# A change to a kernel

A Trainium2 kernel in Tile for eight cores. Each change is traced through the code before it is run; then its result is given, and at the end why.

## The inputs

From the reference program:

~~~python
kernel_name = 'mk_seq_preln_d1_jaxref_r4_8b9ab8'
~~~

The reference program's inputs, by name, type and shape, before any split over the cores:

~~~text
L0_attn_x: bfloat16 [2, 1024, 512]
L0_attn_Wq: bfloat16 [512, 64]
L0_attn_Wk: bfloat16 [512, 64]
L0_attn_Wv: bfloat16 [512, 128]
L0_attn_Wo: bfloat16 [128, 512]
L0_attn_Wb: bfloat16 [512, 64]
L0_attn_bb: bfloat16 [64]
L0_attn_Wd: bfloat16 [512, 64]
L0_attn_bd: bfloat16 [64]
L0_ffn_w1: bfloat16 [1408, 512]
L0_ffn_w2: bfloat16 [1408, 512]
L0_ffn_w3: bfloat16 [512, 1408]
~~~

## The kernel

This version passes the check below.

~~~python
import numpy as np
import ml_dtypes
from concourse import mybir
import concourse.bass as bass
from concourse.libnrt import PhysicalAddress, get_dma_mask_from_physical, logical_to_physical_core_id
A = mybir.AluOpType
F = mybir.ActivationFunctionType
ET = mybir.EngineType
BF = mybir.dt.bfloat16
F32 = mybir.dt.float32
F16 = mybir.dt.float16
I16 = mybir.dt.int16
U16 = mybir.dt.uint16
ALL8 = ("core_a", "core_b", "hbm")
EPS_LN = 1e-5
EPS_Q = 1e-8
NW = 1408 * 512
LEV = [64, 32, 16, 8, 4]
NLEV = len(LEV)
NCOL = 9
def input_shard_spec():
    return {
        "L0_attn_x": ("core_a", ("core_b", "hbm"), None),
        "L0_ffn_w1": (ALL8, None),
        "L0_ffn_w2": (ALL8, None),
        "L0_ffn_w3": (ALL8, None),
    }
def _tables():
    C = 128
    r = np.arange(C)[:, None]
    t = np.arange(C)[None, :]
    M = np.zeros((C, NCOL + 1, C), np.float32)
    M[:, 0] = -1.0 * (r <= t)
    for i, b in enumerate(LEV):
        mid = t // (2 * b) * 2 * b + b
        M[:, 1 + i] = -1.0 * np.where(t < mid, (r > t) & (r < mid), (r >= mid) & (r <= t))
    for j in range(3):
        M[:, 6 + j] = -1.0 * ((r <= t) & (r > 4 * (t // 4) + j))
    M[:, 9] = -1.0 * (r > t)
    mask = np.zeros((C, 3, C), np.float32)
    s = np.arange(C)[:, None]
    mask[:, 0] = (s // 4 == t // 4) & (s <= t)
    for i, b in ((1, 4), (2, 8)):
        mask[:, i] = (s // (2 * b) == t // (2 * b)) & (s % (2 * b) < b) & (t % (2 * b) >= b)
    return M.reshape(C, -1), mask.reshape(C, -1)
def kernel(tc, ins, outs):
    nc = tc.nc
    out = outs[0]
    G8 = [list(range(8))]
    x = ins["L0_attn_x"]
    M_np, mask_np = _tables()
    mt_d = nc.inline_tensor(M_np.astype(np.float16), name="mt")
    mk_d = nc.inline_tensor(mask_np.astype(np.float16), name="mk")
    id_d = nc.inline_tensor(np.eye(128, dtype=np.float32).astype(ml_dtypes.bfloat16), name="ident")
    cm_np = np.zeros((8, 128, 5), np.float32)
    for c in range(8):
        m = [1.0 if j < c % 4 else 0.0 for j in range(3)]
        cm_np[c, :] = [1 - m[1], 1 - m[2], m[0], m[1], m[2]]
    cm_d = nc.inline_tensor(cm_np, name="coremask")
    v, s, pe, gp, sy = nc.vector, nc.scalar, nc.tensor, nc.gpsimd, nc.sync
    with tc.sbuf_pool(name="sb", bufs=1) as sb, tc.psum_pool(name="ps", bufs=1) as ps:
        def T(shape, dt, name):
            return sb.tile(shape, dt, name=name)
        def P(tag, shape=None, dt=F32, name=None):
            return ps.tile(shape or [128, 512], dt, name=name or tag, tag=tag)
        MP = [(0, 2), (2, 6), (6, 11)]
        KP = [(0, 6), (6, 11)]
        gall = T([128, 8, 4], F32, "gall")
        sall = T([128, 8, 130], BF, "sall")
        w12all = [T([128, 8, (b - a) * 128], BF, f"w12all{i}") for i, (a, b) in enumerate(MP)]
        w3all = [T([128, 8, (b - a) * 64], BF, f"w3all{i}") for i, (a, b) in enumerate(KP)]
        land = [T([128, 8, 512], BF, "land0"), T([128, 8, 256], BF, "land1"), T([128, 8, 256], BF, "land2")]
        shared = [gall, sall] + w12all + w3all + land
        with tc.collective(replica_groups=G8, shared_outs=[t[:] for t in shared], sems=13) as cc, \
                tc.manual_schedule(engines={ET.PE, ET.Activation, ET.DVE, ET.SP, ET.Pool}):
            sem = iter(cc.sems)
            def bcast(dst, src):
                h = next(sem)
                inc = cc.remote_dma_broadcast_einops(dst[:], src, remote_sem=h, repeat="R p f -> S p R f")
                cc.wait_inc(h, inc, acquire=[dst[:]])
            s.preload_act_table_set("natural_log_exp_and_others")
            x_sb = T([128, 2, 512], BF, "x_sb")
            W3 = T([128, 3, 4, 64], BF, "W3")
            Wv = T([128, 4, 128], BF, "Wv")
            Wq = T([128, 4, 64], BF, "Wq")
            stage = T([128, 4, 64], BF, "stage_wb")
            v4 = lambda nm: ins[nm][:, :].rearrange("(p a) k -> p a k", a=4)
            w12 = [T([88, 2, 512], BF, f"w{i}s") for i in (1, 2)]
            w3s = T([64, 1408], BF, "w3s")
            Mt = T([128, 1280], F16, "Mt")
            mk = T([128, 384], F16, "mk")
            wo = T([128, 512], BF, "wo")
            cm = T([128, 5], F32, "cm")
            ident = T([128, 128], BF, "ident_sb")
            brow = T([128, 128], BF, "brow")
            bst = T([1, 64], BF, "bst")
            bdc = T([128, 1], BF, "bdc")
            top = T([128, 128], BF, "top")
            sy.dma_start(out=x_sb[:, 0, :], in_=x[0, 0:128, :])
            sy.dma_start(out=stage[:], in_=v4("L0_attn_Wb"))
            sy.dma_start(out=x_sb[:, 1, :], in_=x[0, 128:256, :])
            sy.dma_start(out=W3[:, 1], in_=v4("L0_attn_Wd"))
            sy.dma_start(out=W3[:, 2], in_=v4("L0_attn_Wk"))
            for i, nm in enumerate(("L0_ffn_w1", "L0_ffn_w2")):
                sy.dma_start(out=w12[i][:], in_=ins[nm][:, :].rearrange("(j p) d -> p j d", j=2))
            sy.dma_start(out=Wv[:], in_=v4("L0_attn_Wv"))
            sy.dma_start(out=w3s[:], in_=ins["L0_ffn_w3"][:, :])
            sy.dma_start(out=Mt[:], in_=mt_d[:, :])
            sy.dma_start(out=Wq[:], in_=v4("L0_attn_Wq"))
            sy.dma_start(out=wo[:], in_=ins["L0_attn_Wo"][:, :])
            pid_sp = sy.partition_id()
            sy.dma_start(out=cm[:], in_=cm_d[bass.ds(pid_sp, 1), :, :].rearrange("o p f -> (o p) f"))
            gp.dma_start(out=ident[:], in_=id_d[:, :])
            gp.dma_start(out=bst[:], in_=ins["L0_attn_bb"][:].rearrange("(o k) -> o k", o=1))
            gp.memset(brow[:], 0.0)
            gp.dma_start(out=brow[0:1, 64:128], in_=ins["L0_attn_bd"][:].rearrange("(o k) -> o k", o=1))
            gp.memset(top[:], 0.0)
            gp.memset(top[0:1, :], 1.0)
            ones = T([128, 128], BF, "ones")
            gp.memset(ones[:], 1.0)
            onesf = T([128, 128], F32, "onesf")
            gp.memset(onesf[:], 1.0)
            neg = T([128, 128], F16, "neg")
            gp.memset(neg[:], -1.0)
            gp.tensor_scalar(out=brow[0:1, 0:64], in0=bst[:], scalar1=-1.0, scalar2=None, op0=A.mult)
            gp.dma_start(out=mk[:], in_=mk_d[:, :])
            for c in range(2):
                gp.dma_start(out=bdc[c * 64:(c + 1) * 64, :], in_=ins["L0_attn_bd"][:].rearrange("(k o) -> k o", o=1))
            kz = T([128, 516], BF, "kz")
            gp.memset(kz[:], 0.0)
            tl = T([128, 2], F32, "tl")
            gp.memset(tl[:], 1.0)
            bdf = T([128, 1], F32, "bdf")
            gp.tensor_copy(bdf[:], bdc[:])
            dmy = T([128, 128], BF, "dmy")
            v.memset(dmy[:], 0.0)
            epst = T([128, 1], F32, "epst")
            v.memset(epst[:], EPS_LN)
            gpart = T([128, 4], F32, "gpart")
            v.memset(gpart[:], 0.0)
            s_send = T([128, 130], BF, "s_send")
            v.memset(s_send[:, 128:130], 0.0)
            pid_v = v.partition_id()
            base_v = (pid_v // 4) * 4
            s.activation(W3[:, 0], stage[:], F.Copy, scale=-1.0)
            def fill(dst, n):
                for _ in range(n):
                    pe.matmul(dst[:, 0:128], lhsT=dmy[:], rhs=dmy[:], start=True, stop=True)
            fill(P("b4", name="DM"), 37)
            def stats(src, tag):
                st = T([128, 6], F32, "st" + tag)
                v.bn_stats(st[:], src)
                mv = T([128, 2], F32, "mv" + tag)
                return lambda: (v.bn_aggr(mv[:], st[:]), mv)[1]
            def rstd(mv, tag):
                lv = T([128, 1], F32, "lv" + tag)
                s.activation(lv[:], mv[:, 1:2], F.Ln, bias=epst[:])
                rs = T([128, 1], F32, "rs" + tag)
                s.activation(rs[:], lv[:], F.Exp, scale=-0.5)
                return rs
            xT = T([128, 4, 256], BF, "xT")
            hx = T([128, 2, 512], BF, "hx")
            tpx = [P("b3", [128, 4, 128], BF, "tpx0"), P("b7", [128, 4, 128], BF, "tpx1")]
            TM = [P(f"b{c}", name=f"TM{c}") for c in range(2)]
            KM = P("b4", name="KM")
            V = P("b2", name="V")
            def xpose(c):
                for a in range(4):
                    pe.transpose(tpx[c][:, a, :], hx[:, c, :].rearrange("p (d a) -> p a d", a=4)[:, a, :], ident[:])
            def proj(c):
                cs = slice(c * 128, (c + 1) * 128)
                for a in range(4):
                    pe.matmul(TM[c][:, 0:192], lhsT=xT[:, a, cs], rhs=W3[:, :, a, :], start=(a == 0), stop=False)
                pe.matmul(TM[c][:, 0:128], lhsT=top[:], rhs=brow[:], start=False, stop=True)
            def projv(c):
                cs = slice(c * 128, (c + 1) * 128)
                for a in range(4):
                    pe.matmul(V[:, c * 128:(c + 1) * 128], lhsT=xT[:, a, cs], rhs=Wv[:, a, :], start=(a == 0), stop=(a == 3))
            def projk(c, g, w):
                cs = slice(c * 128, (c + 1) * 128)
                o = (KM if g else V)[c * 64:(c + 1) * 64, g * 128:(g + 1) * 128]
                for a in range(4):
                    pe.matmul(o, lhsT=w[:, a, :], rhs=xT[:, a, cs], start=(a == 0), stop=(a == 3))
            def apply(dst, src, mv, rs):
                v.tensor_scalar(out=dst, in0=src, scalar1=mv[:, 0:1], scalar2=rs[:], op0=A.subtract, op1=A.mult)
            ab = T([88, 2, 1024], BF, "ab")
            ab3 = T([64, 1408], BF, "ab3")
            def absw(dst, src):
                v.tensor_scalar(out=dst.bitcast(U16), in0=src.bitcast(U16), scalar1=0x7FFF, scalar2=None, op0=A.bitwise_and)
            raw12 = T([128, 1408], BF, "raw12")
            tpw = {}
            def wpose(i, mm=(0, 11)):
                if i < 2:
                    tp = tpw[i] = P(f"b{5 + i}", [128, 4, 176], BF, f"tpw{i}")
                    for k in range(4):
                        for j in range(2):
                            pe.transpose(tp[:, k, j * 88:(j + 1) * 88], w12[i][:, j, k * 128:(k + 1) * 128], ident[0:88, 0:88])
                else:
                    if 2 not in tpw:
                        tpw[2] = P("b6", [128, 11, 64], BF, "tpw3")
                    tp = tpw[2]
                    for m in range(*mm):
                        pe.transpose(tp[:, m, :], w3s[:, m:1408:11], ident[0:64, 0:64])
            def wevac(i, p, f):
                a, b = MP[p]
                o = raw12[:, a * 128:b * 128].rearrange("p (q m w k) -> p w k q m", q=16, w=2, k=4)[:, i]
                f(o, tpw[i][:].rearrange("p k (q m) -> p k q m", m=11)[:, :, :, a:b])
            e = T([128, 2, 128], F32, "e")
            u = T([128, 2, 128], F32, "u")
            l = T([128, 2, 128], F32, "l")
            L = T([128, 2, 64], F16, "L")
            Lf = L[:].rearrange("p c k -> p (c k)")
            dtm = T([128, 2, 64], F32, "dtm")
            dk = T([128, 2, 64], F32, "dk")
            vsb = T([128, 2, 128], BF, "vsb")
            ek = T([128, 128], F32, "ek")
            uk = T([128, 128], F32, "uk")
            lk = T([128, 128], F32, "lk")
            def sp_u(dst, src):
                v.tensor_scalar(out=dst, in0=src, scalar1=1e18, scalar2=1.0, op0=A.min, op1=A.add)
            def sp_L(c):
                v.scalar_tensor_tensor(out=L[:, c], in0=TM[c][:, 0:64], scalar=6.0e4, in1=l[:, c, 0:64], op0=A.min, op1=A.max)
            def sp_d(c):
                v.tensor_tensor(out=dtm[:, c], in0=TM[c][:, 64:128], in1=l[:, c, 64:128], op=A.max)
            f0 = stats(x_sb[:, 0], "a0")
            mv0 = f0()
            f1 = stats(x_sb[:, 1], "a1")
            rs0 = rstd(mv0, "a0")
            mv1 = f1()
            rs1 = rstd(mv1, "a1")
            xc = T([128, 2, 512], BF, "xc")
            def centre(c, mv):
                v.tensor_scalar(out=xc[:, c], in0=x_sb[:, c], scalar1=mv[:, 0:1], scalar2=None, op0=A.subtract)
            apply(hx[:, 0], x_sb[:, 0], mv0, rs0)
            centre(0, mv0)
            xpose(0)
            wpose(0)
            apply(hx[:, 1], x_sb[:, 1], mv1, rs1)
            xpose(1)
            wpose(1)
            absw(ab[:, 0], w12[0][:].rearrange("p j d -> p (j d)"))
            s.copy(xT[:, :, 0:128], tpx[0][:])
            absw(ab[:, 1], w12[1][:].rearrange("p j d -> p (j d)"))
            GP = P("b3", name="GP")
            def magsum(i):
                src, n, k1 = (ab[:, i], 88, 8) if i < 2 else (ab3, 64, 11)
                for k in range(k1):
                    pe.matmul(GP[:, i:i + 1], lhsT=src[:, k * 128:(k + 1) * 128], rhs=ones[0:n, 0:1], start=(k == 0), stop=(k == k1 - 1))
            v.tensor_copy(xT[:, :, 128:256], tpx[1][:])
            proj(0)
            proj(1)
            for p in range(3):
                wevac(0, p, s.copy)
            wevac(1, 0, s.copy)
            absw(ab3[:], w3s[:])
            centre(1, mv1)
            s.activation(e[:, 0], TM[0][:, 0:128], F.Exp)
            s.activation(e[:, 1], TM[1][:, 0:128], F.Exp)
            projv(0)
            projv(1)
            sp_u(u[:, 0], e[:, 0])
            s.activation(l[:, 0], u[:, 0], F.Ln)
            sp_u(u[:, 1], e[:, 1])
            s.activation(l[:, 1], u[:, 1], F.Ln)
            for c in range(2):
                projk(c, 2, W3[:, 1])
            sp_L(0)
            sp_L(1)
            s.copy(vsb[:], V[:, 0:256].rearrange("p (c d) -> p c d", c=2))
            magsum(0)
            magsum(1)
            sp_d(0)
            sp_d(1)
            s.activation(ek[:], KM[:, 256:384], F.Exp, bias=bdf[:])
            wevac(1, 1, s.copy)
            for c in range(2):
                v.tensor_tensor(out=dk[:, c], in0=TM[c][:, 128:192], in1=dtm[:, c], op=A.mult)
            sfx = Mt[:, 1152:1280]
            SU = P("b7", name="SU")
            pe.matmul(SU[:, 64:128], lhsT=sfx, rhs=L[:, 1, :], start=True, stop=True)
            pe.matmul(SU[:, 128:192], lhsT=sfx, rhs=L[:, 0, :], start=True, stop=True)
            pe.matmul(SU[:, 0:64], lhsT=sfx, rhs=L[:, 0, :], start=True, stop=False)
            pe.matmul(SU[:, 0:64], lhsT=neg[:], rhs=L[:, 1, :], start=False, stop=True)
            for h in range(2):
                hs = slice(h * 64, h * 64 + 64)
                pe.matmul(SU[hs, 192:193], lhsT=L[:, 0, :], rhs=neg[:, 0:1], start=True, stop=False)
                pe.matmul(SU[hs, 192:193], lhsT=L[:, 1, :], rhs=neg[:, 0:1], start=False, stop=True)
            pe.matmul(SU[64:128, 193:194], lhsT=L[:, 0, :], rhs=neg[:, 0:1], start=True, stop=True)
            magsum(2)
            sp_u(uk[:], ek[:])
            v.tensor_copy(gpart[:, 0:3], GP[:, 0:3])
            bcast(gall, gpart[:])
            es = T([128, 192], F32, "es")
            s.activation(es[:], SU[:, 0:192], F.Exp)
            s.activation(s_send[:, 128:129], SU[:, 192:193], F.Exp)
            s.activation(tl[64:128, 0:1], SU[64:128, 193:194], F.Exp)
            s.activation(lk[:], uk[:], F.Ln)
            wevac(1, 2, s.copy)
            for c in range(2):
                projk(c, 1, W3[:, 2])
            DA = P("b5", name="DA")
            pe.matmul(DA[:], lhsT=Lf, rhs=Mt[:, 512:1024], start=True, stop=True)
            ks = T([128, 192], BF, "ks")
            v.tensor_tensor(out=ks[:, 0:128], in0=es[:, 0:128], in1=dk[:].rearrange("p c k -> p (c k)"), op=A.mult)
            v.tensor_tensor(out=ks[:, 128:192], in0=es[:, 128:192], in1=dk[:, 0], op=A.mult)
            dkm = T([128, 128], F32, "dkm")
            dkb = T([128, 128], BF, "dkb")
            v.scalar_tensor_tensor(out=dkm[:], in0=KM[:, 256:384], scalar=bdf[:], in1=lk[:], op0=A.add, op1=A.max)
            E = T([128, NCOL, 128], BF, "E")
            Ef = E[:].rearrange("p n t -> p (n t)")
            s.activation(Ef[:, 512:1024], DA[:], F.Exp)
            wom = T([128, 1], F32, "wom")
            woj = T([128, 512], BF, "woj")
            woc = T([128, 512], BF, "woc")
            s.activation(woj[:], wo[:], F.Copy, scale=1.0 / 512, accum_out=wom[:])
            ST = P("b1", name="ST")
            for h in range(2):
                hs = slice(h * 64, h * 64 + 64)
                for c in range(2):
                    pe.matmul(ST[hs, 0:128], lhsT=ks[:, c * 64:(c + 1) * 64], rhs=vsb[:, c, :], start=(c == 0), stop=(c == 1))
            pe.matmul(ST[64:128, 128:256], lhsT=ks[:, 128:192], rhs=vsb[:, 0, :], start=True, stop=True)
            for c in range(2):
                projk(c, 0, Wq)
            GD = P("b7", name="GD")
            GA = GD[:, 0:32]
            pe.matmul(GA, lhsT=onesf[:], rhs=gall[:].rearrange("p r f -> p (r f)"), start=True, stop=True)
            pe.matmul(GD[:, 128:256], lhsT=Lf, rhs=Mt[:, 1024:1152], start=True, stop=True)
            DB = P("b0", name="DB")
            pe.matmul(DB[:], lhsT=Lf, rhs=Mt[:, 0:512], start=True, stop=True)
            qb = T([128, 128], BF, "qb")
            s.copy(qb[:], V[:, 0:128])
            v.tensor_copy(s_send[:, 0:128], ST[:, 0:128])
            bcast(sall, s_send[:])
            v.tensor_tensor(out=dkb[:], in0=KM[:, 128:256], in1=dkm[:], op=A.mult)
            wpose(2)
            gam = T([128, 4], F32, "gam")
            inv = T([128, 4], F32, "inv")
            v.tensor_reduce(out=gam[:], in_=GA.rearrange("p (r f) -> p f r", r=8), axis=mybir.AxisListType.X, op=A.add)
            v.tensor_copy(kz[:].rearrange("p (j s) -> p j s", s=129)[:, :, 0:128:4], dkb[:].rearrange("p (t j) -> p j t", j=4))
            s.activation(Ef[:, 1024:1152], GD[:, 128:256], F.Exp)
            s.activation(Ef[:, 0:512], DB[:], F.Exp)
            raw3 = T([128, 704], BF, "raw3")
            SC, OT, Y = {}, {}, {}
            for c in range(2):
                SC[c] = P("b3" if c else "b5", name=f"SC{c}")
            Q = T([128, NCOL, 128], BF, "Q")
            K = T([128, NLEV, 128], BF, "K")
            def qmul(a, b):
                v.tensor_tensor(out=Q[:, a:b], in0=E[:, a:b], in1=qb[:].unsqueeze(1).to_broadcast([128, b - a, 128]), op=A.mult)
            def kmul(a, b):
                v.tensor_tensor(out=K[:, a:b], in0=E[:, 1 + a:1 + b], in1=dkb[:].unsqueeze(1).to_broadcast([128, b - a, 128]), op=A.mult)
            cp = T([128, 3], F32, "cp")
            gp.tensor_scalar(out=cp[:], in0=cm[:, 2:5], scalar1=tl[:, 0:1], scalar2=None, op0=A.mult)
            v.tensor_scalar(out=inv[:], in0=gam[:], scalar1=1.0 / NW, scalar2=EPS_Q, op0=A.mult, op1=A.add)
            gp.tensor_tensor(out=Q[:, 8], in0=E[:, 8], in1=qb[:], op=A.mult)
            qmul(4, 8)
            v.reciprocal(inv[:], inv[:])
            kmul(3, 5)
            qmul(1, 4)
            gp.tensor_tensor(out=Q[:, 0], in0=E[:, 0], in1=qb[:], op=A.mult)
            kmul(0, 3)
            q12 = T([128, 176, 2, 4], I16, "q12")
            q3 = T([128, 704], I16, "q3")
            s12 = T([128, 1408], BF, "s12")
            s3 = T([128, 704], BF, "s3")
            r12 = raw12[:].rearrange("p (i w k) -> p i w k", w=2, k=4)
            q12f = q12[:].rearrange("p i w k -> p (i w k)")
            am = T([128, 2, 512], BF, "am")
            def score_a():
                for j in range(4):
                    for c in range(2):
                        rows = slice(c * 64, (c + 1) * 64)
                        rhs = qb[rows, :] if j == 3 else Q[rows, 6 + j, :]
                        pe.matmul(SC[c][:, 0:128], lhsT=kz[rows, j * 128:(j + 1) * 128], rhs=rhs, start=(j == 0), stop=(j == 3))
                for i, li in ((1, 4), (2, 3)):
                    for c in range(2):
                        rows = slice(c * 64, (c + 1) * 64)
                        pe.matmul(SC[c][:, i * 128:(i + 1) * 128], lhsT=K[rows, li, :], rhs=Q[rows, 1 + li, :], start=True, stop=True)
            def score_b(c):
                rows = slice(c * 64, (c + 1) * 64)
                S = SC[c]
                for li in range(3):
                    b = LEV[li]
                    for p0 in range(0, 128, 2 * b):
                        pe.matmul(S[p0:p0 + b, 384 + p0 + b:384 + p0 + 2 * b], lhsT=K[rows, li, p0:p0 + b], rhs=Q[rows, 1 + li, p0 + b:p0 + 2 * b], start=True, stop=True)
            def attend(c, lo, hi):
                o = OT[c][:, 0:128]
                for i in range(lo, hi):
                    pe.matmul(o, lhsT=vsb[:, c, :], rhs=am[:, c, i * 128:(i + 1) * 128], start=(i == 0), stop=False)
            Qw = T([128, 3, 128], BF, "Qw")
            def incoming(c):
                rows = slice(c * 64, (c + 1) * 64)
                o = OT[c][:, 0:128]
                for j in (2, 1, 0):
                    pe.matmul(o, lhsT=Sl[rows, j, :], rhs=Qw[rows, j], start=False, stop=(j == 0))
            oT = T([128, 256], BF, "oT")
            yT = T([128, 2, 4, 128], BF, "yT")
            sq = T([128, 2, 4, 128], BF, "sq")
            rb = T([128, 2, 128], F32, "rb")
            rl = T([128, 2, 128], F32, "rl")
            x2T = T([128, 2, 4, 128], BF, "x2T")
            ysb = T([128, 2, 512], F32, "ysb")
            YT, SS = {}, {}
            def centred_x(c, h):
                b = (("b5", "b6") if c else ("b4", "b1"))[h]
                YT.setdefault(c, {})[h] = P(b, [128, 2, 128], F32, f"YT{c}{b}")
                for a in (2 * h, 2 * h + 1):
                    pe.matmul(YT[c][a // 2][:, a % 2], lhsT=xc[:, c, a * 128:(a + 1) * 128], rhs=ident[:], start=(a % 2 == 0), stop=False)
            def centred_o(c):
                for a in range(4):
                    pe.matmul(YT[c][a // 2][:, a % 2], lhsT=woc[:, a * 128:(a + 1) * 128], rhs=oT[:, c * 128:(c + 1) * 128], start=False, stop=(a % 2 == 1))
            def sq_out(c, h):
                s.activation(sq[:, c, 2 * h:2 * h + 2], YT[c][h][:], F.Square)
                v.tensor_copy(yT[:, c, 2 - 2 * h:4 - 2 * h], YT[c][1 - h][:])
            def sumsq(c):
                SS[c] = P("b3", [128, 128], F32, f"SS{c}")
                for a in range(4):
                    pe.matmul(SS[c][:], lhsT=ones[:], rhs=sq[:, c, a], start=(a == 0), stop=(a == 3))
            def rstd_y(c):
                s.activation(rl[:, c], SS[c][:], F.Ln, scale=1.0 / 512, bias=epst[:])
                s.activation(rb[:, c], rl[:, c], F.Exp, scale=-0.5)
            def scale_y(c):
                v.tensor_tensor(out=x2T[:, c], in0=yT[:, c], in1=rb[:, c].unsqueeze(1).to_broadcast([128, 4, 128]), op=A.mult)
            def rows_x(c):
                Y[c] = P("b7", name=f"Y{c}")
                pe.matmul(Y[c][:], lhsT=ident[:], rhs=x_sb[:, c, :], start=True, stop=False)
            def rows_o(c):
                pe.matmul(Y[c][:], lhsT=oT[:, c * 128:(c + 1) * 128], rhs=wo[:], start=False, stop=True)
            def quant_v(p):
                a, b = MP[p][0] * 16, MP[p][1] * 16
                for w in range(2):
                    v.tensor_scalar(out=q12[:, a:b, w, :], in0=r12[:, a:b, w, :], scalar1=inv[:, w:w + 1], scalar2=1.0, op0=A.mult, op1=A.min)
                quant_b(p)
            def quant_a(p):
                a, b = MP[p][0] * 16, MP[p][1] * 16
                for w in range(2):
                    s.activation(q12[:, a:b, w, :], r12[:, a:b, w, :], F.Copy, scale=inv[:, w:w + 1])
            def quant_b(p):
                a, b = MP[p][0] * 128, MP[p][1] * 128
                v.tensor_scalar(out=s12[:, a:b], in0=q12f[:, a:b], scalar1=1.0, scalar2=-1.0, op0=A.min, op1=A.max)
                bcast(w12all[p], s12[:, a:b])
            quant_a(0)
            S0 = T([128, 128], BF, "S0")
            s.copy(S0[64:128], ST[64:128, 128:256])
            s.copy(raw3[:], tpw[2][:].rearrange("p m h -> p (m h)"))
            for c in range(2):
                fill(SC[c][:, 384:512], 1)
            score_a()
            rows_x(0)
            score_b(0)
            score_b(1)
            centred_x(0, 0)
            centred_x(0, 1)
            tt = T([128, 2], F32, "tt")
            cw = T([128, 2], F32, "cw")
            Sl = T([128, 3, 128], BF, "Sl")
            quant_b(0)
            v.tensor_tensor(out=tt[:], in0=sall[:, bass.ds(base_v + 1, 2), 128], in1=cm[:, 0:2], op=A.max)
            gp.tensor_scalar(out=cw[:], in0=cp[:, 0:2], scalar1=tt[:, 1:2], scalar2=None, op0=A.mult)
            gp.tensor_scalar(out=Qw[:, 0], in0=Q[:, 0], scalar1=cw[:, 0:1], scalar2=tt[:, 0:1], op0=A.mult, op1=A.mult)
            s.activation(Qw[:, 2], Q[:, 0], F.Copy, scale=cp[:, 2:3])
            v.tensor_tensor(out=am[:, 0, 0:384], in0=SC[0][:, 0:384], in1=mk[:], op=A.mult)
            s.copy(am[:, 0, 384:512], SC[0][:, 384:512])
            s.activation(Qw[:, 1], Q[:, 0], F.Copy, scale=cw[:, 1:2])
            v.tensor_copy(Sl[:], sall[:, bass.ds(base_v, 3), 0:128])
            v.tensor_tensor(out=am[:, 1, 0:384], in0=SC[1][:, 0:384], in1=mk[:], op=A.mult)
            s.copy(am[:, 1, 384:512], SC[1][:, 384:512])
            v.tensor_scalar(out=woc[:], in0=wo[:], scalar1=wom[:], scalar2=None, op0=A.subtract)
            OT[0] = P("b2", name="OT0")
            attend(0, 0, 4)
            centred_x(1, 1)
            incoming(0)
            OT[1] = P("b0", name="OT1")
            attend(1, 0, 4)
            s.copy(oT[:, 0:128], OT[0][:, 0:128])
            quant_v(1)
            centred_o(0)
            pe.matmul(OT[1][:, 0:128], lhsT=S0[64:128], rhs=Q[64:128, 0, :], start=False, stop=False)
            incoming(1)
            centred_x(1, 0)
            sq_out(0, 0)
            s.copy(oT[:, 128:256], OT[1][:, 0:128])
            sq_out(0, 1)
            quant_v(2)
            v.tensor_scalar(out=q3[:], in0=raw3[:], scalar1=inv[:, 2:3], scalar2=1.0, op0=A.mult, op1=A.min)
            rows_o(0)
            sumsq(0)
            rstd_y(0)
            centred_o(1)
            sq_out(1, 0)
            sq_out(1, 1)
            scale_y(0)
            hid = T([128, 2, 11, 128], BF, "hid")
            GR = [(0, 2), (2, 4), (4, 6), (6, 8), (8, 10), (10, 11)]
            XB = [4, 1, 5, 6, 2]
            xn = [0]
            def up(c, g, raw=False):
                m0, m1 = GR[g]
                n = m1 - m0
                X = P(f"b{XB[xn[0] % 5]}", [128, 2, 2, 128], F32, f"X{c}_{g}")
                xn[0] += 1
                for w in range(2):
                    for m in range(m0, m1):
                        pi = [i for i, (a, b) in enumerate(MP) if a <= m < b][0]
                        st8 = (MP[pi][1] - MP[pi][0]) * 8
                        wv = w12all[pi][:].rearrange("p r f -> p (r f)").rearrange("p (c s) -> p s c", s=st8)
                        for k in range(4):
                            pe.matmul(X[:, w, m - m0, :], lhsT=wv[:, (m - MP[pi][0]) * 8 + w * 4 + k, :], rhs=(yT if raw else x2T)[:, c, k, :], start=(k == 0), stop=(k == 3))
                return X
            def gate(c, g, X, raw=False):
                m0, m1 = GR[g]
                n = m1 - m0
                sg = sb.tile([128, 2, 128], F32, name="sg", tag="sg", bufs=3)
                s.activation(sg[:, 0:n], X[:, 0, 0:n], F.Sigmoid)
                (gp if raw else v).tensor_tensor(out=hid[:, c, m0:m1, :], in0=X[:, 1, 0:n], in1=sg[:, 0:n], op=A.mult)
            def scaled(c, X):
                Xs = sb.tile([128, 2, 2, 128], F32, name="Xs", tag="Xs", bufs=4)
                v.tensor_tensor(out=Xs[:], in0=X[:], in1=rb[:, c].unsqueeze(1).unsqueeze(1).to_broadcast([128, 2, 2, 128]), op=A.mult)
                return Xs
            def down(c, d0, d1, m0=0, m1=11):
                for m in range(m0, m1):
                    pi = [i for i, (a, b) in enumerate(KP) if a <= m < b][0]
                    wv = w3all[pi][:].rearrange("p r (m d) -> p m r d", d=64)
                    pe.matmul(Z[c, d0][:, d0 * 64:d1 * 64], lhsT=hid[:, c, m, :], rhs=wv[:, m - KP[pi][0], d0:d1], start=(m == 0), stop=(m == 10))
            def settle(c, d0, d1):
                v.tensor_tensor(out=zsb[:, c, d0:d1], in0=Z[c, d0 // 64][:, d0:d1], in1=ysb[:, c, d0:d1], op=A.add)
            zsb = T([128, 2, 512], BF, "zsb")
            Z = {}
            X = up(0, 0, True)
            sumsq(1)
            rstd_y(1)
            s.preload_act_table_set("sigmoid_and_others")
            s.copy(ysb[:, 0], Y[0][:])
            Xs = [scaled(0, X)]
            v.tensor_scalar(out=s3[:], in0=q3[:], scalar1=-1.0, scalar2=None, op0=A.max)
            for i in range(len(KP)):
                bcast(w3all[i], s3[:, KP[i][0] * 64:KP[i][1] * 64])
            X = up(1, 0, True)
            Xs.append(scaled(1, X))
            scale_y(1)
            gate(0, 0, Xs[0], True)
            gate(1, 0, Xs[1], True)
            for c, g in ((0, 1), (0, 2), (1, 1), (0, 3), (0, 4), (0, 5)):
                gate(c, g, up(c, g))
                if (c, g) == (1, 1):
                    Y[1] = P("b0", name="Y1")
                    pe.matmul(Y[1][:], lhsT=oT[:, 128:256], rhs=wo[:], start=True, stop=True)
                    v.tensor_tensor(out=ysb[:, 1], in0=Y[1][:], in1=x_sb[:, 1], op=A.add)
            Z[0, 0] = P("b3", name="Z0")
            down(0, 0, 8)
            settle(0, 0, 512)
            for g in range(2, 6):
                gate(1, g, up(1, g))
            pieces = [(0, 0, 512, 1), (1, 0, 256, 2), (1, 256, 512, 2)]
            for i, b in enumerate(("b0", "b7", "b3", "b2")):
                Z[1, 2 * i] = P(b, name=f"Z1{i}")
            down(1, 0, 2, 0, 8)
            down(1, 2, 4, 0, 4)
            down(1, 0, 2, 8, 11)
            settle(1, 0, 128)
            down(1, 2, 4, 4, 11)
            settle(1, 128, 256)
            for i in (2, 3):
                down(1, 2 * i, 2 * i + 2)
                settle(1, 128 * i, 128 * i + 128)
            psem = list(sem)[:6]
            ov = out[:, :, :].rearrange("b t d -> (b t) d").rearrange("(r c p) d -> c p r d", c=2, p=128)
            for arm in tc.SwitchCoreId([ET.Pool, ET.SP], n=128):
                r = arm.logical % 8
                phys = [logical_to_physical_core_id(arm.logical - r + q, arm.node_id_4, trn_type="TRN2") for q in range(8)]
                masks = [get_dma_mask_from_physical(p, phys[0]) for p in phys]
                pa = PhysicalAddress.from_phys(phys[0], node_id=arm.node_id_4)
                for i, (c, d0, d1, n) in enumerate(pieces):
                    w = (d1 - d0) // n
                    for p in range(0, d1 - d0 if r else 0, w):
                        cc.remote_dma(land[i][:, r, p:p + w], zsb[:, c, d0 + p:d0 + p + w], remote_sem=psem[2 * i + (r >= 4)], pid=pa.pnc, routing_id=pa.rid, dma_engine_mask=masks[r])
                    if not r:
                        sy.dma_start(out=ov[c][:, 0, d0:d1], in_=zsb[:, c, d0:d1])
                        for h, (a, b) in enumerate(((1, 4), (4, 8))):
                            cc.wait_inc(psem[2 * i + h], n * sum(bin(masks[q]).count("1") for q in range(a, b)), acquire=[land[i][:, a:b]])
                            sy.dma_start(out=ov[c][:, a:b, d0:d1], in_=land[i][:, a:b])
~~~

## The check

Each version is built for the chip and then run in the instruction-level simulator with its race detector on. The run must end, and the outputs must be finite and agree with the reference within bounds. A version can fail by a data race, a semaphore race, a deadlock, NaN or inf, wrong values, a read of memory that it has not written, or a refusal by the build. The simulator fills memory that was never written with NaN and refuses most reads of bytes that still belong to an earlier tile. Tile gives a tile its slot at its first write; tiles of one tag take their slots in the order in which the code first writes them, while other ready work may be reordered; a deadlock over slots is found when the kernel is built.

## Change 1, to the kernel above

~~~diff
--- before.py
+++ after.py
@@ -343,6 +343,7 @@
             SC, OT, Y = {}, {}, {}
             for c in range(2):
                 SC[c] = P("b3" if c else "b5", name=f"SC{c}")
+            SD = P("b7", name="SD")
             Q = T([128, NCOL, 128], BF, "Q")
             K = T([128, NLEV, 128], BF, "K")
             def qmul(a, b):
@@ -378,11 +379,10 @@
                         pe.matmul(SC[c][:, i * 128:(i + 1) * 128], lhsT=K[rows, li, :], rhs=Q[rows, 1 + li, :], start=True, stop=True)
             def score_b(c):
                 rows = slice(c * 64, (c + 1) * 64)
-                S = SC[c]
                 for li in range(3):
                     b = LEV[li]
                     for p0 in range(0, 128, 2 * b):
-                        pe.matmul(S[p0:p0 + b, 384 + p0 + b:384 + p0 + 2 * b], lhsT=K[rows, li, p0:p0 + b], rhs=Q[rows, 1 + li, p0 + b:p0 + 2 * b], start=True, stop=True)
+                        pe.matmul(SD[p0:p0 + b, c * 128 + p0 + b:c * 128 + p0 + 2 * b], lhsT=K[rows, li, p0:p0 + b], rhs=Q[rows, 1 + li, p0 + b:p0 + 2 * b], start=True, stop=True)
             def attend(c, lo, hi):
                 o = OT[c][:, 0:128]
                 for i in range(lo, hi):
@@ -442,11 +442,10 @@
             quant_a(0)
             S0 = T([128, 128], BF, "S0")
             s.copy(S0[64:128], ST[64:128, 128:256])
-            s.copy(raw3[:], tpw[2][:].rearrange("p m h -> p (m h)"))
-            for c in range(2):
-                fill(SC[c][:, 384:512], 1)
+            for c in range(2):
+                fill(SD[:, c * 128:(c + 1) * 128], 1)
             score_a()
-            rows_x(0)
+            quant_b(0)
             score_b(0)
             score_b(1)
             centred_x(0, 0)
@@ -454,17 +453,16 @@
             tt = T([128, 2], F32, "tt")
             cw = T([128, 2], F32, "cw")
             Sl = T([128, 3, 128], BF, "Sl")
-            quant_b(0)
+            v.tensor_tensor(out=am[:, 0, 0:384], in0=SC[0][:, 0:384], in1=mk[:], op=A.mult)
+            s.activation(Qw[:, 2], Q[:, 0], F.Copy, scale=cp[:, 2:3])
+            s.copy(am[:, :, 384:512], SD[:, 0:256].rearrange("p (c t) -> p c t", c=2))
             v.tensor_tensor(out=tt[:], in0=sall[:, bass.ds(base_v + 1, 2), 128], in1=cm[:, 0:2], op=A.max)
-            gp.tensor_scalar(out=cw[:], in0=cp[:, 0:2], scalar1=tt[:, 1:2], scalar2=None, op0=A.mult)
+            v.tensor_scalar(out=cw[:], in0=cp[:, 0:2], scalar1=tt[:, 1:2], scalar2=None, op0=A.mult)
             gp.tensor_scalar(out=Qw[:, 0], in0=Q[:, 0], scalar1=cw[:, 0:1], scalar2=tt[:, 0:1], op0=A.mult, op1=A.mult)
-            s.activation(Qw[:, 2], Q[:, 0], F.Copy, scale=cp[:, 2:3])
-            v.tensor_tensor(out=am[:, 0, 0:384], in0=SC[0][:, 0:384], in1=mk[:], op=A.mult)
-            s.copy(am[:, 0, 384:512], SC[0][:, 384:512])
             s.activation(Qw[:, 1], Q[:, 0], F.Copy, scale=cw[:, 1:2])
             v.tensor_copy(Sl[:], sall[:, bass.ds(base_v, 3), 0:128])
             v.tensor_tensor(out=am[:, 1, 0:384], in0=SC[1][:, 0:384], in1=mk[:], op=A.mult)
-            s.copy(am[:, 1, 384:512], SC[1][:, 384:512])
+            s.copy(raw3[:], tpw[2][:].rearrange("p m h -> p (m h)"))
             v.tensor_scalar(out=woc[:], in0=wo[:], scalar1=wom[:], scalar2=None, op0=A.subtract)
             OT[0] = P("b2", name="OT0")
             attend(0, 0, 4)
@@ -483,6 +481,7 @@
             sq_out(0, 1)
             quant_v(2)
             v.tensor_scalar(out=q3[:], in0=raw3[:], scalar1=inv[:, 2:3], scalar2=1.0, op0=A.mult, op1=A.min)
+            rows_x(0)
             rows_o(0)
             sumsq(0)
             rstd_y(0)
~~~

### Trace

1. Hunks in order.
 - (a) New PSUM tile `SD = P("b7", name="SD")`.
 - (b) `score_b` writes `SD[p0:p0+b, c*128+...]` instead of `SC[c][..., 384+...]`.
 - (c) `raw3` copy removed here; fills go to `SD` columns 0:256; `rows_x(0)` removed; `quant_b(0)` placed before `score_b`.
 - (d) `am` and `Qw[:, 2]` lines reordered, one copy of `SD` into `am[:, :, 384:512]`, `cw` moved from Pool to DVE, `raw3` copy placed after the `am[:, 1]` product.
 - (e) `rows_x(0)` stands just before `rows_o(0)`.

2. Tag b7. The first-write order is tpx1, SU, GD, SD, Y0, Z1. GD's readers are the `gam` reduce and `s.activation(Ef[:, 1024:1152], GD[:, 128:256], F.Exp)`, both earlier in the code than the fills. Y0 is now created inside the later `rows_x(0)`, after SD's only read, the ACT copy into `am`. PE reaches `rows_x(0)` after `attend`, which already needs that copy. No slot cycle forms.

3. Tag b6. Does the late `raw3` copy trap PE? tpw3 must be free before YT1b6, first written by `centred_x(1, 1)`. The ACT copy precedes that point and needs `wpose(2)`, which is done; ahead of it in ACT stands `Qw[:, 1]`, which needs `cw`, `tt` and the `sall` arrival. None of those needs `centred_x(1, 1)`. The `q3` reader comes later on DVE. Closed.

4. Bytes of SD. Each fill writes 128 partitions by 128 fp32 columns: 0:128, then 128:256. The copy reads exactly 256 columns, 1 KiB of a 2 KiB bank. `score_b` with c=0, b=64 writes [0:64, 64:128]; b=32 writes [0:32, 32:64] and [64:96, 96:128]; b=16 ends at [96:112, 112:128]. For c=1 the columns gain 128. Each `start=True` clears bits but not data, and none accumulates, so the zeros survive. SC columns 0:384 are all written by `score_a`, and nothing reads 384:512 now.

5. Operands. The copy is [128, 2, 128] on both sides, fp32 PSUM to bf16 SBUF on ACT. `cw` on DVE has SBUF operands at partition 0 and an fp32 pointer scalar; Pool's `Qw[:, 0]` reads it through a dependency that Tile tracks. Legal.

6. Semaphores. `bcast` calls keep their order: gall, sall, w12all0, w12all1, w12all2, then w3all. Moving `quant_b(0)` past PE work leaves `next(sem)` in sequence. DVE now runs `quant_b(0)`, the `am[:, 0]` product, then `tt`; the product needs only `score_a`. No cycle.

7. Row tiles. Who shares a bank on PE now? `score_b(0)` takes `K[0:64]` and `Q[0:64]`, so its row tile starts at 0. `score_b(1)` takes `K[64:128]`, so its row tile starts at 64. Before, they wrote b5 and b3; `score_a` still alternates c between those two banks. Now both write b7.

8. Is queue order enough there? The Trainium skill's PSUM page says different row tiles cannot access one PSUM bank at the same time, that software must synchronise them, and that two such writes of one tiling mode into one bank × quadrant raise a collision. The TensorE tiling section says matmuls in distinct row groups run concurrently, starting about 4 ns apart.

9. Trips at the seam. The last four of `score_b(0)` (b=16) write partitions 0:16, 32:48, 64:80 and 96:112, N=16. The next PE instruction is c=1, b=64, writing partitions 0:64, columns 192:256. Its immediate predecessor is in quadrant 3, but the ones writing quadrants 0 and 1 are only four and three short matmuls ahead. Disjoint columns do not help, since the rule is by bank. No wait sits between the calls: both operand sets were ready for the earlier matmuls or depend on the same K and Q writes, and Tile gives TensorE pairs queue order only.

10. Could other code be doing this already? OT1 mixes full-height `attend` with rows 64:128, but those share array rows. GP mixes heights that all start at row 0. The disjoint 0:64 and 64:128 pair in one tile is new.

11. Weighing. Slots, bytes, values and semaphores close. The remaining fault is the unordered pair of row tiles in bank b7 at the `score_b(0)` to `score_b(1)` seam, expected to be reported as a PSUM bank conflict. Uncertainty stays on whether the detector counts short matmuls that start in order, with the adjacent pair in different quadrants. The forecast is a data race, held moderately.

Verdict before the run: it fails with a data race (chance of passing: 42 in 100).

### Result

The version failed with a data race.

~~~text
concourse.bass_interp.WorkerRaceCondition: Worker process crashed during simulation: 1 (exit code 1), 2 (exit code 1), 3 (exit code 1), 4 (exit code 1), 5 (exit code 1), 6 (exit code 1), 7 (exit code 1), 8 (exit code 1)
Worker 1 raised bass_rust.PsumBankConflict: PSUM bank conflict (core 0): PE WRITE(SD_453) and the earlier PE WRITE(SD_453) both use PSUM bank 2, partitions 0-31, and nothing orders them: the earlier instruction is PE instruction #347 and engine PE is only synchronized with PE instructions through #295. PSUM collision: two Tensor Engine matmuls from different row tiles (stationary operands at SBUF partitions 0 and 64, tiling mode 64x64) write the same PSUM bank quadrant (partitions 0-63 and 0-63) without ordering. The PE array runs different row tiles of one tiling mode concurrently; on trn2 th [cut]
Prior Instruction I-500 :  PE Matmult out=[dt.float32@SD_453_set+64:[[512, 64], [1, 64]]] in=[dt.bfloat16@Q_454_set+192:[[1152, 64], [1, 64]], dt.bfloat16@K_455_set:[[640, 64], [1, 64]]] start_tensor_calc=True stop_tensor_calc=True tile_size=(64, 64) tile_position=(0, 0) ldweights=False  layer=timed_kernel
Current Instruction I-507 :  PE Matmult out=[dt.float32@SD_453_set+192:[[512, 64], [1, 64]]] in=[dt.bfloat16@Q_454_set+73920:[[1152, 64], [1, 64]], dt.bfloat16@K_455_set+40960:[[640, 64], [1, 64]]] start_tensor_calc=True stop_tensor_calc=True tile_size=(64, 64) tile_position=(64, 0) ldweights=False  layer=timed_kernel
Prior Instruction Traceback:
File "kernel.py", line 449, in kernel
score_b(0)
File "kernel.py", line 385, in score_b
pe.matmul(SD[p0:p0 + b, c * 128 + p0 + b:c * 128 + p0 + 2 * b], lhsT=K[rows, li, p0:p0 + b], rhs=Q[rows, 1 + li, p0 + b:p0 + 2 * b], start=True, stop=True)
~~~

## Trying a fix

Steps 7 to 9 found it: I-500 is `score_b(0)` at b=64, columns 64:128, row tile 0; I-507 is `score_b(1)` at b=64, columns 192:256, row tile 64. Both write partitions 0-63 of tag b7, the message's bank 2. Each row tile needs its own bank.

~~~diff
--- before.py
+++ after.py
@@ -344,5 +344,5 @@
             for c in range(2):
                 SC[c] = P("b3" if c else "b5", name=f"SC{c}")
-            SD = P("b7", name="SD")
+            SD = [P("b7", name="SD0"), P("b0", name="SD1")]
             Q = T([128, NCOL, 128], BF, "Q")
             K = T([128, NLEV, 128], BF, "K")
@@ -383,5 +383,5 @@
                     b = LEV[li]
                     for p0 in range(0, 128, 2 * b):
-                        pe.matmul(SD[p0:p0 + b, c * 128 + p0 + b:c * 128 + p0 + 2 * b], lhsT=K[rows, li, p0:p0 + b], rhs=Q[rows, 1 + li, p0 + b:p0 + 2 * b], start=True, stop=True)
+                        pe.matmul(SD[c][p0:p0 + b, p0 + b:p0 + 2 * b], lhsT=K[rows, li, p0:p0 + b], rhs=Q[rows, 1 + li, p0 + b:p0 + 2 * b], start=True, stop=True)
             def attend(c, lo, hi):
                 o = OT[c][:, 0:128]
@@ -444,5 +444,5 @@
             s.copy(S0[64:128], ST[64:128, 128:256])
             for c in range(2):
-                fill(SD[:, c * 128:(c + 1) * 128], 1)
+                fill(SD[c][:, 0:128], 1)
             score_a()
             quant_b(0)
@@ -456,5 +456,6 @@
             v.tensor_tensor(out=am[:, 0, 0:384], in0=SC[0][:, 0:384], in1=mk[:], op=A.mult)
             s.activation(Qw[:, 2], Q[:, 0], F.Copy, scale=cp[:, 2:3])
-            s.copy(am[:, :, 384:512], SD[:, 0:256].rearrange("p (c t) -> p c t", c=2))
+            for c in range(2):
+                s.copy(am[:, c, 384:512], SD[c][:, 0:128])
             v.tensor_tensor(out=tt[:], in0=sall[:, bass.ds(base_v + 1, 2), 128], in1=cm[:, 0:2], op=A.max)
             v.tensor_scalar(out=cw[:], in0=cp[:, 0:2], scalar1=tt[:, 1:2], scalar2=None, op0=A.mult)
~~~

`score_b(0)` now writes b7 and `score_b(1)` writes b0, so the row tiles of these two calls no longer meet in one bank. Tag b0 runs TM0, DB, SD1, OT1, Y1, Z10: DB's last reader is an earlier ACT Exp, and `attend(1, 0, 4)` already needs the copy that frees SD1. Eight banks still suffice. The remaining risk is a fault in the reordered lines that the first run never reached; a pass is likely. Chance of passing: 88 in 100.

The patched version passed the check.

The run confirms that the build accepts separate banks for the two `score_b` calls and that the reordered lines pass; the patched version was not run on a chip. The patch cures the conflict. The single copy of `SD` becomes two, and the fill of `SD[1]` now also waits for the Exp read of `DB`. "Each row tile needs its own bank" is too strict: a wait between the two calls would also order them.

## Why change 1 failed

The Trainium skill's PSUM page gives the deciding rule: writes from different row tiles of one tiling mode into one bank × quadrant must be ordered, and disjoint columns do not help. Tile adds only queue order. Before the change, `S = SC[c]` kept the halves in tags b5 and b3. For writes from different row tiles of one tiling mode, the page measured error 1004 on a chip at four or more columns. Whether this pair, with six matmuls between, truly overlaps there was not measured.

The trace in hindsight. Steps 7 to 9 decided it. Recounted, the 16-column matmuls on quadrants 0 and 1 are four and three places ahead of the first c=1 matmul, as step 9 says, while the reported earlier write is the b=64 one, seven places ahead.

The failing run settles the doubt of step 11 in part: the checker counts matmuls that only start in queue order, and an adjacent pair in different quadrants does not excuse an older one. Of the short 16-column matmuls the message says nothing. It had got past the build, which finds a deadlock over slots, so it bears out that much of steps 2 and 3. It stopped before it could test the values or the reordered lines that follow `score_b(1)`. The pass of the patched version, which keeps the reordered lines, bears out steps 2 to 6 as far as they apply to it. Its slots in b0 and its two copies are its own.

To carry over. When a change merges per-half PSUM outputs into one tile, check whether the halves' stationary operands start at different SBUF partitions, such as 0 and 64. Two unordered row tiles writing one bank × quadrant can collide even at disjoint columns.
